# A change to a kernel

A Trainium2 kernel in Tile for eight cores. Each change is traced through the code before it is run; then its result is given, and at the end why.

## The inputs

From the reference program:

~~~python
kernel_name = 'mk_perceiver_d1_seqx_r2_ac9f15'
~~~

The reference program's inputs, by name, type and shape, before any split over the cores:

~~~text
x: bfloat16 [1, 256, 2048]
ctx_4096: bfloat16 [1, 25088, 2048]
L0_attn_Wq: bfloat16 [2048, 64, 32]
L0_attn_bq: bfloat16 [64, 32]
L0_attn_Wk: bfloat16 [2048, 64, 8]
L0_attn_bk: bfloat16 [64, 8]
L0_attn_Wv: bfloat16 [2048, 64, 8]
L0_attn_bv: bfloat16 [64, 8]
L0_ffn_W_base: bfloat16 [2048, 2048]
L0_ffn_b_base: bfloat16 [2048]
L0_ffn_W_gate: bfloat16 [8, 2048]
L0_ffn_A: bfloat16 [8, 16, 2048]
L0_ffn_B: bfloat16 [8, 2048, 16]
~~~

## The kernel

This version passes the check below.

~~~python
import concourse.bass as bass
import concourse.tile as tile
from concourse import mybir
bf = mybir.dt.bfloat16
f32 = mybir.dt.float32
u32 = mybir.dt.uint32
AF = mybir.ActivationFunctionType
ALU = mybir.AluOpType
AX = mybir.AxisListType
G8 = [list(range(8))]
ALL = ("core_a", "core_b", "hbm")
def input_shard_spec():
    return {
        "ctx_4096": (None, ALL, None),
        "L0_attn_Wq": (ALL, None, None),
        "L0_ffn_W_base": (ALL, None),
        "L0_ffn_b_base": (ALL,),
        "L0_ffn_B": (None, ALL, None),
    }
CT = 4096
T0 = 25 * CT
T1 = T0 + 9 * CT
QT = T1 + 8 * CT
P0O = QT + 32768
CONST = P0O + 4352
WC = 392
def kernel(tc, ins, outs):
    nc = tc.nc
    x, ctx = ins["x"], ins["ctx_4096"]
    Wq, bq = ins["L0_attn_Wq"], ins["L0_attn_bq"]
    Wk, bk = ins["L0_attn_Wk"], ins["L0_attn_bk"]
    Wv, bv = ins["L0_attn_Wv"], ins["L0_attn_bv"]
    Wb, bb = ins["L0_ffn_W_base"], ins["L0_ffn_b_base"]
    Wg, A, B = ins["L0_ffn_W_gate"], ins["L0_ffn_A"], ins["L0_ffn_B"]
    out = outs[0]
    wqs_loc = nc.dram_tensor("wqs_loc", [128, 1024], bf)
    wqs_all = nc.dram_tensor("wqs_all", [1024, 1024], bf)
    with tc.sbuf_pool(name="big", bufs=1) as sp, tc.psum_pool(name="ps", bufs=1) as pp, tc.manual_schedule(engines={mybir.EngineType.Activation, mybir.EngineType.Pool, mybir.EngineType.SP, mybir.EngineType.DVE, mybir.EngineType.PE}):
        cnt = [0]
        def st(shape, dt, off):
            cnt[0] += 1
            return sp.tile(shape, dt, name=f"s{cnt[0]}", offset=off)
        def pt(shape, dt, bank):
            cnt[0] += 1
            return pp.tile(shape, dt, name=f"p{cnt[0]}", offset=bank * 2048)
        coff = [CONST]
        def const(shape, dt):
            n = 1
            for s in shape[1:]:
                n *= s
            nb = n * mybir.dt.size(dt)
            o = coff[0]
            coff[0] += (nb + 31) // 32 * 32
            return st(shape, dt, o)
        ident = const([128, 128], bf)
        nc.gpsimd.memset(ident[:], 0.0)
        nc.gpsimd.affine_select(out=ident[:], in_=ident[:], pattern=[[-1, 128]], compare_op=ALU.not_equal,
                                fill=1.0, base=0, channel_multiplier=1)
        mask = const([128, 32], bf)
        with nc.allow_low_precision(reason="0/1 masks are exact in bf16"):
            nc.vector.tensor_reduce(out=mask[:], in_=ident[:].rearrange("p (c t) -> p t c", c=4), axis=AX.X, op=ALU.add)
        repi = const([128, 4, 32], bf)
        nc.vector.tensor_copy(repi[:], mask[:].unsqueeze(1).to_broadcast([128, 4, 32]))
        hm = const([128, 2], f32)
        nc.vector.tensor_reduce(out=hm[:, 0:1], in_=ident[:].rearrange("p (m h) -> p h m", h=2)[:, 0], axis=AX.X, op=ALU.add)
        nc.vector.tensor_scalar(out=hm[:, 1:2], in0=hm[:, 0:1], scalar1=-1.0, scalar2=1.0, op0=ALU.mult, op1=ALU.add)
        biasB = const([128, 3, 2, 64], f32)
        xmT = const([128, 16, 32], bf)
        xst = const([128, 2, 8], f32)
        mr = const([128, 2, 4], f32)
        la = const([128, 2, 4], f32)
        sm = const([128, 2, 16], f32)
        nc.scalar.activation(out=xst[:, 0, 7:8], in_=hm[:, 0:1], func=AF.Exp)
        xt = [st([128, 2048], bf, (18 + h) * CT) for h in range(2)]
        nc.sync.dma_start(out=xt[0][:], in_=x[0, 0:128, :])
        ct = [None] * 25
        def load_ctx(t):
            ct[t] = st([128, 2048], bf, t * CT)
            if t < 24:
                nc.sync.dma_start(out=ct[t][:], in_=ctx[0, t * 128:(t + 1) * 128, :])
            else:
                nc.sync.dma_start(out=ct[t][0:64, :], in_=ctx[0, 3072:3136, :])
        xo = st([32, 2048], bf, 17 * CT)
        sel = const([128, 16], bf)
        for t in (0, 1, 2, 3):
            load_ctx(t)
        nc.sync.dma_start(out=xt[1][:], in_=x[0, 128:256, :])
        for t in (4, 24, 5, 6, 7):
            load_ctx(t)
        pid = nc.sync.partition_id()
        nc.sync.dma_start(out=xo[:], in_=x[0, bass.ds(pid * 32, 32), :])
        nc.sync.dma_start(out=sel[:], in_=ident[:, bass.ds(pid * 16, 16)])
        for t in range(8, 17):
            load_ctx(t)
        def own_x_T(bank):
            ps = pt([128, 16, 32], bf, bank)
            for t in range(16):
                nc.tensor.transpose(ps[:, t, :], xo[:].rearrange("p (m t) -> p t m", t=16)[:, t], ident[0:32, 0:32])
            nc.scalar.copy(xmT[:], ps[:])
        def rsqrt(y, v, a, u):
            i32 = mybir.dt.int32
            cols = [slice(c, c + 1) for c in range(y.shape[1])]
            nc.vector.tensor_scalar(out=y.bitcast(i32), in0=v.bitcast(i32), scalar1=-0.5, scalar2=float(0x5F3759DF), op0=ALU.mult, op1=ALU.add)
            for k in cols:
                nc.vector.scalar_tensor_tensor(out=a[:, k], in0=y[:, k], scalar=v[:, k], in1=y[:, k], op0=ALU.mult, op1=ALU.mult)
            nc.vector.scalar_tensor_tensor(out=y, in0=a, scalar=-3.0, in1=y, op0=ALU.add, op1=ALU.mult)
            for k in cols:
                nc.vector.scalar_tensor_tensor(out=a[:, k], in0=y[:, k], scalar=v[:, k], in1=y[:, k], op0=ALU.mult, op1=ALU.mult)
            nc.vector.tensor_scalar(out=y, in0=y, scalar1=-0.01171875, scalar2=None, op0=ALU.mult)
            nc.vector.scalar_tensor_tensor(out=u, in0=a, scalar=-40.0 / 3, in1=a, op0=ALU.add, op1=ALU.mult)
            nc.vector.scalar_tensor_tensor(out=y, in0=u, scalar=80.0, in1=y, op0=ALU.add, op1=ALU.mult)
        qT = st([128, 2, 64, 128], bf, QT)
        scrs = [None, None]
        def x_sums(h):
            scr = scrs[h] = st([128, 2048], bf, (22 + h) * CT)
            s = xst[:, h]
            if h == 0:
                a, b = (1024, 2048)
                nc.vector.reduce_sum(out=s[:, 0:1], in_=xt[h][:, 0:a], axis=AX.X)
                nc.scalar.activation(out=scr[:, a:b], in_=xt[h][:, a:b], func=AF.Copy, accum_out=s[:, 1:2])
                nc.vector.tensor_tensor(out=s[:, 2:3], in0=s[:, 0:1], in1=s[:, 1:2], op=ALU.add)
            else:
                half = scr[:].bitcast(f32)
                nc.gpsimd.tensor_tensor(out=half, in0=xt[h][:, 0:1024], in1=xt[h][:, 1024:2048], op=ALU.add)
                nc.vector.reduce_sum(out=s[:, 2:3], in_=half, axis=AX.X)
            nc.vector.tensor_scalar(out=s[:, 2:3], in0=s[:, 2:3], scalar1=1.0 / 2048, scalar2=None, op0=ALU.mult)
        def x_center(h):
            nc.vector.tensor_scalar(out=xt[h][:], in0=xt[h][:], scalar1=xst[:, h, 2:3], scalar2=None, op0=ALU.subtract)
            xT = st([128, 1024], f32, (20 + h) * CT)
            nc.vector.transpose(xT[:], xt[h][:].bitcast(f32))
            return xT
        def x_var(h):
            scr = scrs[h]
            s = xst[:, h]
            nc.scalar.activation(out=scr[:], in_=xt[h][:], func=AF.Square, accum_out=s[:, 3:4])
        def x_rstd(h):
            s = xst[:, h]
            nc.vector.tensor_scalar(out=s[:, 4:5], in0=s[:, 3:4], scalar1=1.0 / 2048, scalar2=1e-5, op0=ALU.mult, op1=ALU.add)
            rsqrt(s[:, 6:7], s[:, 4:5], s[:, 0:1], s[:, 1:2])
            nc.vector.tensor_scalar(out=s[:, 7:8], in0=s[:, 6:7], scalar1=-1.0, scalar2=None, op0=ALU.mult)
        def q_half(h, c, k, xT, eng):
            ps = pt([128, 2, 512], f32, 4 + 2 * k)
            xb = xT[:].bitcast(bf)
            for i in range(2):
                r = slice(64 * k + 32 * i, 64 * k + 32 * i + 32)
                nc.tensor.matmul(ps[:, i, :], lhsT=repi[r].rearrange("p i a -> p (i a)"), rhs=xb[r, c * 512:(c + 1) * 512], start=True, stop=True)
            for i in range(2):
                o = qT[:, h, c * 16:(c + 1) * 16, 64 * k + 32 * i:64 * k + 32 * i + 32].rearrange("p (j e) b -> p j b e", e=2)
                src = ps[:, i, :].rearrange("p (j b e) -> p j b e", j=8, e=2)
                if eng is nc.scalar:
                    nc.scalar.copy(o, src)
                else:
                    eng.tensor_copy(o, src)
        blocks = [list(range(8)) + [24], list(range(8, 16)), [16] + list(range(18, 24)) + [17]]
        toff = [T0, T1, T0]
        T = [None] * 3
        P = [None] * 3
        poff = [P0O, T0 + 8 * CT, T1]
        def do_T(b, k):
            if T[b] is None:
                T[b] = st([128, len(blocks[b]), 2048], bf, toff[b])
            t = blocks[b][k]
            n = 64 if t == 24 else 128
            nc.vector.transpose(T[b][0:n, k, :].bitcast(f32), ct[t][0:n, :].bitcast(f32))
        units = {}
        def qk(b, h, je0, je1, t0=0, t1=9):
            if (b, h) not in units:
                units[b, h] = pt([128, 4, 512], f32, 4 * ((2 * b + h) % 2))
            ps = units[b, h]
            for je in range(je0, je1):
                j, e = je // 2, je % 2
                for i in range(4):
                    n = min(t1, 9 if (b == 0 and i < 2) else 8)
                    v = T[b][:].rearrange("p t (j b e) -> p t j b e", j=32, e=2)
                    nc.tensor.matmul(ps[:, i, t0 * 32:n * 32].rearrange("p (t b) -> p t b", b=32),
                                     lhsT=qT[32 * i:32 * i + 32, h, je, :],
                                     rhs=v[32 * i:32 * i + 32, t0:n, j, :, e],
                                     start=(je == 0 and t0 == 0), stop=(je == 63 and t1 == 9))
        def softmax(b, h):
            ps = units[b, h]
            if P[b] is None:
                nt = len(blocks[b])
                P[b] = st([128, 2, nt * 128 - (64 if b == 0 else 0)], bf, poff[b])
            s = sm[:, h]
            m = mr[:, h, b:b + 1]
            nc.vector.tensor_reduce(out=s[:, 0:1], in_=ps[:, :, 0:256], axis=AX.XY, op=ALU.max)
            if b == 0:
                nc.vector.tensor_reduce(out=s[:, 14:15], in_=ps[:, 0:2, 256:288], axis=AX.XY, op=ALU.max)
                nc.vector.tensor_tensor(out=s[:, 0:1], in0=s[:, 0:1], in1=s[:, 14:15], op=ALU.max)
                nc.vector.tensor_copy(m, s[:, 0:1])
            else:
                nc.vector.tensor_tensor(out=m, in0=mr[:, h, b - 1:b], in1=s[:, 0:1], op=ALU.max)
            nb = s[:, 1 + b:2 + b]
            nc.vector.tensor_tensor(out=nb, in0=m, in1=xst[:, h, 7:8], op=ALU.mult)
            rs = xst[:, h, 6:7]
            nc.scalar.activation(out=P[b][:, h, 0:1024].rearrange("p (t i b) -> p i t b", i=4, b=32),
                                 in_=ps[:, :, 0:256].rearrange("p i (t b) -> p i t b", b=32),
                                 func=AF.Exp, bias=nb, scale=rs, accum_out=la[:, h, b:b + 1])
            if b == 0:
                nc.scalar.activation(out=P[b][:, h, 1024:1088].rearrange("p (i b) -> p i b", i=2), in_=ps[:, 0:2, 256:288],
                                     func=AF.Exp, bias=nb, scale=rs, accum_out=s[:, 15:16])
        def tail_sum(h):
            nc.vector.tensor_tensor(out=la[:, h, 0:1], in0=la[:, h, 0:1], in1=sm[:, h, 15:16], op=ALU.add)
        x_sums(0)
        xT0 = x_center(0)
        x_var(0)
        for k in range(4):
            do_T(0, k)
        warm = pt([128, 512], f32, 0)
        def dummies():
            for n in (512, 256):
                nc.tensor.matmul(warm[:, 0:n], lhsT=ident[:], rhs=ct[0][:, 0:n], start=True, stop=True)
        x_sums(1)
        do_T(0, 8)
        xT1 = x_center(1)
        for k in (4, 5, 6, 7):
            do_T(0, k)
        for c in range(4):
            for k in range(2):
                q_half(0, c, k, xT0, nc.scalar)
                if c:
                    dummies()
        qk(0, 0, 0, 48, 0, 4)
        q_half(1, 0, 0, xT1, nc.scalar)
        q_half(1, 0, 1, xT1, nc.scalar)
        qk(0, 0, 48, 64, 0, 4)
        def prep_wq():
            wq = st([128, 2, 2048], bf, T1 + CT)
            qt = [st([128, 512], f32, T1 + 3 * CT + i * 2048) for i in range(2)]
            ws = st([128, 1024], bf, T1 + 7 * CT + 2048)
            for c in range(2):
                nc.sync.dma_start(out=wq[:, c], in_=Wq.rearrange("(p a) d h -> a p (d h)", a=2)[c])
            for c in range(2):
                v = wq[:, c].rearrange("p (x r) -> p x r", r=4)
                for k in range(2):
                    nc.gpsimd.tensor_tensor(out=qt[k][:], in0=v[:, :, 2 * k], in1=v[:, :, 2 * k + 1], op=ALU.add)
                nc.gpsimd.tensor_tensor(out=ws[:, c * 512:(c + 1) * 512], in0=qt[0][:], in1=qt[1][:], op=ALU.add)
            return ws
        def prep_bias():
            br = st([128, 3072], bf, T1 + 5 * CT)
            nc.sync.dma_start(out=br[:, 0:2048], in_=bq.rearrange("(o d) h -> o (d h)", o=1).to_broadcast([128, 2048]))
            nc.sync.dma_start(out=br[:, 2048:2560], in_=bk.rearrange("(o d) h -> o (d h)", o=1).to_broadcast([128, 512]))
            nc.sync.dma_start(out=br[:, 2560:3072], in_=bv.rearrange("(o d) h -> o (d h)", o=1).to_broadcast([128, 512]))
            q4 = br[:, 0:2048].rearrange("p (x r) -> p x r", r=4)
            qs = st([128, 512], f32, T1 + 6 * CT + 2048)
            q2 = st([128, 512], f32, T1 + 7 * CT)
            nc.gpsimd.tensor_tensor(out=qs[:], in0=q4[:, :, 0], in1=q4[:, :, 1], op=ALU.add)
            nc.gpsimd.tensor_tensor(out=q2[:], in0=q4[:, :, 2], in1=q4[:, :, 3], op=ALU.add)
            nc.gpsimd.tensor_tensor(out=qs[:], in0=qs[:], in1=q2[:], op=ALU.add)
            for s, src in ((0, qs[:]), (1, br[:, 2048:2560]), (2, br[:, 2560:3072])):
                for cg in range(4):
                    r = slice(32 * cg, 32 * cg + 32)
                    nc.gpsimd.tensor_copy(biasB[r, s], src[r].rearrange("p (d g) -> p g d", g=8)[:, 2 * cg:2 * cg + 2])
        for c in range(1, 4):
            for k in range(2):
                q_half(1, c, k, xT1, nc.vector if c == 3 else nc.scalar)
                qk(0, 0, 20 * c + 10 * k - 20, min(20 * c + 10 * k - 10, 64), 4, 9)
        qk(0, 0, 60, 64, 4, 9)
        x_rstd(0)
        do_T(1, 0)
        softmax(0, 0)
        for k in range(1, 8):
            do_T(1, k)
        x_var(1)
        for t in range(18, 24):
            load_ctx(t)
        qk(0, 1, 0, 64)
        x_rstd(1)
        tail_sum(0)
        softmax(0, 1)
        tail_sum(1)
        qk(1, 0, 0, 50)
        own_x_T(4)
        load_ctx(17)
        qk(1, 0, 50, 64)
        for k in range(4):
            do_T(2, k)
        softmax(1, 0)
        qk(1, 1, 0, 64)
        for k in range(4, 8):
            do_T(2, k)
        softmax(1, 1)
        ws = prep_wq()
        prep_bias()
        nc.sync.dma_start(out=wqs_loc[:], in_=ws[:])
        qk(2, 0, 0, 64)
        softmax(2, 0)
        al = const([128, 2, 4], f32)
        mlx = const([128, 2, 2], f32)
        PT = st([128, 25, 256], bf, T1 + CT)
        dgs = st([128, 2, 2, 128], bf, T1 + CT + 12800)
        def alphas(h):
            nc.scalar.activation(out=al[:, h, 0:2], in_=mr[:, h, 0:2], func=AF.Exp, bias=sm[:, h, 3:4], scale=xst[:, h, 6:7])
            for b in range(2):
                nc.vector.tensor_scalar(out=dgs[:, h, b], in0=ident[:], scalar1=al[:, h, b:b + 1], scalar2=None, op0=ALU.mult)
            nc.vector.tensor_tensor(out=sm[:, h, 8:10], in0=la[:, h, 0:2], in1=al[:, h, 0:2], op=ALU.mult)
            nc.vector.tensor_tensor(out=sm[:, h, 8:9], in0=sm[:, h, 8:9], in1=sm[:, h, 9:10], op=ALU.add)
            nc.vector.tensor_tensor(out=mlx[:, h, 1:2], in0=sm[:, h, 8:9], in1=la[:, h, 2:3], op=ALU.add)
            nc.vector.tensor_scalar(out=mlx[:, h, 0:1], in0=sm[:, h, 3:4], scalar1=-1.0, scalar2=None, op0=ALU.mult)
        order = [(b, k) for b in range(3) for k in range(8)] + [(0, 8)]
        def p_T(h, k, banks):
            grp = order[4 * k:4 * k + 4]
            ps = pt([128, 4, 128], f32, banks[k % len(banks)])
            m = 64 if len(grp) == 1 else 128
            for i, (b, kk) in enumerate(grp):
                nc.tensor.matmul(ps[0:m, i, :], lhsT=P[b][:, h, kk * 128:kk * 128 + m],
                                 rhs=ident[:] if b == 2 else dgs[:, h, b], start=True, stop=True)
            n = len(grp)
            o = PT[0:m, 4 * k:4 * k + n, h * 128:(h + 1) * 128]
            if k % 2 == 0:
                nc.vector.tensor_copy(o, ps[0:m, 0:n, :])
            else:
                nc.scalar.copy(o, ps[0:m, 0:n, :])
        qk(2, 1, 0, 24)
        alphas(0)
        with tc.collective(replica_groups=G8, shared_outs=[wqs_all[:]], sems=1) as cc:
            inc = cc.remote_dma_broadcast_einops(wqs_all[:].rearrange("a b -> (a b)"), wqs_loc[:].rearrange("a b -> (a b)"),
                                                 remote_sem=cc.sems[0], repeat="R c -> S (R c)")
            cc.wait_inc(cc.sems[0], inc, acquire=[wqs_all[:]])
        qk(2, 1, 24, 43)
        for k in range(7):
            p_T(0, k, [0, 1, 2, 3])
            qk(2, 1, 43 + 3 * k, 46 + 3 * k)
        softmax(2, 1)
        alphas(1)
        mla = const([128, 8, 4], f32)
        with tc.collective(replica_groups=G8, shared_outs=[mla[:]], sems=1) as cc:
            inc = cc.remote_dma_broadcast_einops(mla[:], mlx[:].rearrange("p h k -> p (h k)"), remote_sem=cc.sems[0],
                                                 repeat="R p f -> S p R f")
            cc.wait_inc(cc.sems[0], inc, acquire=[mla[:]])
        ct_t = [ct[blocks[b][k]] for (b, k) in order]
        acc = {}
        def pv(t, lo, hi, n0=0, n1=25):
            if t not in acc:
                acc[t] = pt([128, 256], f32, t % 4)
            for n in range(n0, n1):
                m = 64 if n == 24 else 128
                nc.tensor.matmul(acc[t][:, lo:hi], lhsT=ct_t[n][0:m].rearrange("k (m t) -> k t m", t=16)[:, t],
                                 rhs=PT[0:m, n, lo:hi], start=(n == 0), stop=(n == 24))
        pv(0, 0, 128)
        pv(1, 0, 128)
        pv(2, 0, 128)
        for k in range(7):
            p_T(1, k, [4, 5, 6, 7])
            pv(3, 0, 128, 4 * k, min(4 * k + 4, 25))
        pv(0, 128, 256)
        pv(1, 128, 256)
        mo = [P0O + 512]
        def misc(shape, dt):
            n = mybir.dt.size(dt)
            for v in shape[1:]:
                n *= v
            o = mo[0]
            mo[0] += (n + 31) // 32 * 32
            assert mo[0] <= CONST
            return st(shape, dt, o)
        gs = misc([128, 2, 24], f32)
        ones = misc([128, 128], f32)
        send = [misc([128, 8, 32], bf) for _ in range(3)]
        dgf = misc([128, 2, 128], f32)
        nc.gpsimd.memset(ones[:], 1.0 / 2048)
        maskf = misc([128, 32], f32)
        nc.vector.tensor_copy(maskf[:], mask[:])
        onesb = misc([128, 32], bf)
        nc.gpsimd.memset(onesb[:], 1.0)
        ones1 = misc([1, 128], bf)
        nc.gpsimd.memset(ones1[:], 1.0)
        mv = mla[:].rearrange("p r (h k) -> p h k r", h=2)
        nc.vector.tensor_reduce(out=gs[:, :, 0], in_=mv[:, :, 0], axis=AX.X, op=ALU.max)
        nc.vector.tensor_scalar(out=gs[:, :, 1], in0=gs[:, :, 0], scalar1=-1.0, scalar2=None, op0=ALU.mult)
        for h in range(2):
            nc.scalar.activation(out=gs[:, h, 2:10], in_=mv[:, h, 0], func=AF.Exp, bias=gs[:, h, 1:2])
            nc.scalar.activation(out=gs[:, h, 20:21], in_=mlx[:, h, 0:1], func=AF.Exp, bias=gs[:, h, 1:2])
        nc.vector.tensor_tensor(out=gs[:, :, 10:18], in0=gs[:, :, 2:10], in1=mv[:, :, 1], op=ALU.mult)
        nc.vector.tensor_reduce(out=gs[:, :, 18], in_=gs[:, :, 10:18], axis=AX.X, op=ALU.add)
        nc.vector.reciprocal(out=gs[:, :, 19], in_=gs[:, :, 18])
        nc.vector.tensor_scalar(out=gs[:, :, 20], in0=gs[:, :, 20], scalar1=2048.0, scalar2=None, op0=ALU.mult)
        nc.vector.tensor_tensor(out=gs[:, :, 21], in0=gs[:, :, 20], in1=gs[:, :, 19], op=ALU.mult)
        for h in range(2):
            nc.vector.tensor_scalar(out=dgf[:, h], in0=ident[:], scalar1=gs[:, h, 21:22], scalar2=None, op0=ALU.mult)
        gps = pt([128, 256], f32, 4)
        nc.tensor.matmul(gps[:], lhsT=ones[:], rhs=dgf[:].rearrange("p h q -> p (h q)"), start=True, stop=True)
        pv(2, 128, 256)
        pv(3, 128, 256)
        W = st([128, 3, 16, 512], bf, T1 + CT + 12800)
        bo = [T0]
        def phb(shape, dt, at=None):
            n = mybir.dt.size(dt)
            for v in shape[1:]:
                n *= v
            o = bo[0] if at is None else at
            if at is None:
                bo[0] += (n + 31) // 32 * 32
                assert bo[0] <= T1 + CT
            return st(shape, dt, o)
        recvs = [phb([128, 3, 8, 32], bf) for _ in range(5)] + [phb([128, 1, 8, 32], bf)]
        xs = phb([128, 2, 32], f32)
        def recv(t):
            return recvs[t // 3][:, t % 3]
        x1all = phb([128, 16, 8, 32], bf)
        G = phb([128, 256], f32)
        x12 = phb([128, 16, 2, 32], f32)
        x1b = phb([128, 16, 32], bf)
        SG = bo[0]
        nc.vector.tensor_copy(G[:], gps[:])
        wbn = phb([128, 3, 2048], bf)
        gn = phb([8, 2048], bf)
        bn = phb([128, 2, 8, 16], bf)
        fs = {}
        def loads(t):
            q = nc.scalar
            if t == 0:
                for c in range(2):
                    q.dma_start(out=wbn[:, c], in_=Wb[128 * c:128 * c + 128, :])
            elif t == 1:
                q.dma_start(out=wbn[:, 2], in_=A.rearrange("e r f -> (e r) f"))
                q.dma_start(out=gn[:], in_=Wg[:, :])
                for c in range(2):
                    q.dma_start(out=bn[:, c], in_=B[:, c * 128:(c + 1) * 128, :].rearrange("e p r -> p e r"))
            elif t < 10:
                s, c = 1 + (t - 2) // 4, slice(4 * ((t - 2) % 4), 4 * ((t - 2) % 4) + 4)
                q.dma_start(out=W[:, s, c], in_=(Wk, Wv)[s - 1].rearrange("(p t) d g -> p t (d g)", t=16)[:, c])
            elif t < 14:
                c = slice(4 * (t - 10), 4 * (t - 10) + 4)
                q.dma_start(out=W[:, 0, c],
                            in_=wqs_all[:].rearrange("a b -> (a b)").rearrange("(p t c) -> p t c", t=16, c=512)[:, c])
        def wsums(t):
            if t not in (4, 7, 10, 13):
                return
            c = (t - 4) // 3
            src = wbn[:, c] if c < 3 else gn[:]
            o = fs[c] = phb([128 if c < 3 else 8, 5, 128], bf, T0 + 1536 * c)
            with nc.allow_low_precision(reason="sums of 4 and 16 bf16 weights, accumulated in fp32"):
                nc.vector.tensor_reduce(out=o[:, 0:4], in_=src.rearrange("p (m g r) -> p g m r", g=4, r=4), axis=AX.X, op=ALU.add)
                nc.vector.tensor_reduce(out=o[:, 4], in_=o[:, 0:4].rearrange("p g m -> p m g"), axis=AX.X, op=ALU.add)
        stp = pt([128, 2, 32], f32, 5)
        def evac(t):
            nc.vector.tensor_tensor(out=send[t % 3][:].rearrange("p s t -> p (s t)"), in0=acc[t][:], in1=G[:], op=ALU.mult)
        def combine(t):
            a = x12[:, t, 0]
            nc.vector.tensor_reduce(out=a, in_=recv(t).rearrange("p r t -> p t r"), axis=AX.X, op=ALU.add)
            nc.vector.tensor_tensor(out=a, in0=a, in1=xmT[:, t], op=ALU.add)
            if t == 15:
                nc.vector.tensor_tensor(out=x12[:, t, 1], in0=a, in1=a, op=ALU.mult)
            nc.scalar.copy(x1b[:, t], a)
            if t < 15:
                nc.scalar.activation(out=x12[:, t, 1], in_=a, func=AF.Square)
        def accum(t):
            if t == 1:
                nc.vector.tensor_tensor(out=xs[:], in0=x12[:, 0], in1=x12[:, 1], op=ALU.add)
            elif t > 1:
                nc.vector.tensor_tensor(out=xs[:], in0=xs[:], in1=x12[:, t], op=ALU.add)
        def stats(src, first):
            nc.tensor.matmul(stp[:].rearrange("p a t -> p (a t)"), lhsT=ones[:], rhs=src.rearrange("p a t -> p (a t)"),
                             start=first, stop=not first)
        pj = pt([128, 3, 2, 64], f32, 6)
        cs = pt([128, 3, 2, 64], f32, 7)
        def proj(dst, src, t):
            for cg in range(4):
                nc.tensor.matmul(dst[32 * cg:32 * cg + 32], lhsT=src,
                                 rhs=W[:, :, t].rearrange("p s (d g) -> p s g d", g=8)[:, :, 2 * cg:2 * cg + 2],
                                 start=(t == 0), stop=(t == 15), tile_position=(0, 32 * cg))
        def bc_x1(cc, t, sem):
            return cc.remote_dma_broadcast_einops(x1all[:, t], x1b[:, t], remote_sem=sem, repeat="R p t -> S p R t")
        with tc.collective(replica_groups=G8, shared_outs=[r[:] for r in recvs] + [x1all[:]], sems=18) as cc:
            agi = 0
            for t in range(16):
                if t >= 4:
                    pv(t, 0, 256)
                evac(t)
                inc = cc.remote_dma_broadcast_einops(recv(t), send[t % 3][:], remote_sem=cc.sems[t],
                                                     rearrange="R p S f -> S p R f")
                cc.wait_inc(cc.sems[t], inc, acquire=[recv(t)])
                if t >= 1:
                    combine(t - 1)
                    agi += bc_x1(cc, t - 1, cc.sems[16])
                loads(t)
                wsums(t)
                if t >= 2:
                    accum(t - 2)
            accum(14)
            combine(15)
            cc.wait_inc(cc.sems[16], agi, acquire=[x1all[:, 0:15]])
            inc = bc_x1(cc, 15, cc.sems[17])
            cc.wait_inc(cc.sems[17], inc, acquire=[x1all[:, 15:16]])
        for t in range(13):
            proj(cs, onesb[:], t)
        stats(xs[:], True)
        stats(x12[:, 15], False)
        for t in range(13, 16):
            proj(cs, onesb[:], t)
        for t in range(16):
            proj(pj, x1b[:, t], t)
        fo = [0]
        def tmp(shape, dt):
            n = mybir.dt.size(dt)
            for v in shape[1:]:
                n *= v
            o = fo[0]
            fo[0] += (n + 31) // 32 * 32
            assert fo[0] <= T0
            return st(shape, dt, o)
        bbr = tmp([1, 256], bf)
        nc.sync.dma_start(out=bbr[:], in_=bb.rearrange("(o f) -> o f", o=1))
        wt = tmp([128, 16, WC], bf)
        wsum = tmp([128, 6, WC], bf)
        bt = tmp([128, 256], bf)
        def ffn_T(k, bank):
            ps = pt([128, 2, WC], bf, bank)
            n = 2 if k < 10 else 1
            for i in range(n):
                t = 2 * k + i
                for c in range(3):
                    src = wbn[:, c].rearrange("p (m t) -> p t m", t=16)[:, t] if k < 8 else fs[c][:, t - 16]
                    nc.tensor.transpose(ps[:, i, c * 128:(c + 1) * 128], src, ident[:])
                src = gn[:].rearrange("p (m t) -> p t m", t=16)[:, t] if k < 8 else fs[3][:, t - 16]
                nc.tensor.transpose(ps[:, i, 384:392], src, ident[0:8, 0:8])
            o = wt[:, 2 * k:2 * k + n] if k < 8 else wsum[:, 2 * k - 16:2 * k - 16 + n]
            nc.scalar.copy(o, ps[:, 0:n])
        st1 = tmp([128, 2, 32], f32)
        s1 = tmp([128, 8], f32)
        st2 = tmp([128, 2, 32], f32)
        for a in range(2):
            nc.vector.scalar_tensor_tensor(out=st1[:, a], in0=stp[:, a], scalar=1.0, in1=maskf[:], op0=ALU.mult, op1=ALU.mult,
                                           accum_out=s1[:, a:a + 1])
        nc.vector.tensor_scalar(out=s1[:, 2:3], in0=s1[:, 0:1], scalar1=-1.0, scalar2=None, op0=ALU.mult)
        nc.vector.scalar_tensor_tensor(out=s1[:, 3:4], in0=s1[:, 0:1], scalar=s1[:, 2:3], in1=s1[:, 1:2], op0=ALU.mult, op1=ALU.add)
        nc.vector.tensor_scalar(out=s1[:, 4:5], in0=s1[:, 3:4], scalar1=1e-5, scalar2=None, op0=ALU.add)
        rsqrt(s1[:, 5:6], s1[:, 4:5], s1[:, 6:7], s1[:, 7:8])
        csb = tmp([128, 3, 2, 64], f32)
        nc.scalar.copy(csb[:], cs[:])
        nc.scalar.mul(st2[:], stp[:], 16.0)
        yf = tmp([128, 3, 2, 64], f32)
        QK = tmp([128, 2, 2, 64], bf)
        Vd = tmp([128, 2, 2, 64], bf)
        def fix(a, b):
            nc.vector.scalar_tensor_tensor(out=yf[:, a:b], in0=csb[:, a:b], scalar=s1[:, 2:3], in1=pj[:, a:b], op0=ALU.mult, op1=ALU.add)
            nc.vector.scalar_tensor_tensor(out=QK[:] if a == 0 else Vd[:, :, 0], in0=yf[:, a:b] if a == 0 else yf[:, 2],
                                           scalar=s1[:, 5:6], in1=biasB[:, a:b] if a == 0 else biasB[:, 2],
                                           op0=ALU.mult, op1=ALU.add)
        Qm = tmp([128, 2, 32, 64], bf)
        def qmask(t0, t1, eng):
            if eng is nc.scalar:
                for t in range(t0, t1):
                    eng.activation(out=Qm[:, :, t], in_=QK[:, 0], func=AF.Copy, scale=maskf[:, t:t + 1])
            else:
                n = t1 - t0
                eng.tensor_tensor(out=Qm[:, :, t0:t1], in0=QK[:, 0].unsqueeze(2).to_broadcast([128, 2, n, 64]),
                                  in1=mask[:, t0:t1].unsqueeze(1).unsqueeze(3).to_broadcast([128, 2, n, 64]), op=ALU.mult)
        fix(0, 2)
        qmask(0, 8, nc.vector)
        qmask(22, 32, nc.gpsimd)
        qmask(18, 22, nc.scalar)
        qmask(8, 18, nc.vector)
        fix(2, 3)
        nc.gpsimd.tensor_copy(Vd[:, :, 1], Vd[:, :, 0])
        VT1 = tmp([128, 9, 32], bf)
        nc.gpsimd.memset(VT1[:, 8], 1.0)
        S = [pt([128, 8, 64], f32, 2), pt([128, 8, 64], f32, 3)]
        smx = tmp([128, 16], f32)
        Sx = tmp([128, 16, 64], f32)
        Pa = tmp([128, 16, 64], bf)
        PTm = tmp([128, 8, 256], bf)
        def scores(c):
            for pr in range(8):
                for g in range(2):
                    p = 8 * c + pr
                    nc.tensor.matmul(S[c][:, pr], lhsT=Qm[:, g, 2 * p:2 * p + 2].rearrange("p t d -> p (t d)"), rhs=QK[:, 1, g],
                                     start=(g == 0), stop=(g == 1))
        def smax(c):
            r = slice(8 * c, 8 * c + 8)
            nc.vector.tensor_reduce(out=smx[:, r], in_=S[c][:], axis=AX.X, op=ALU.max)
            nc.vector.tensor_tensor(out=Sx[:, r], in0=S[c][:], in1=smx[:, r].unsqueeze(2).to_broadcast([128, 8, 64]), op=ALU.subtract)
            nc.scalar.activation(out=Pa[:, r], in_=Sx[:, r], func=AF.Exp, scale=0.125)
        def p_trans(k):
            ps = pt([128, 2, 256], f32, k)
            for i in range(2):
                q = 2 * k + i
                nc.tensor.matmul(ps[:, i].rearrange("p (m u) -> p m u", u=2), lhsT=Pa[:, 2 * q:2 * q + 2].rearrange("p a e -> p (a e)"),
                                 rhs=ident[:].unsqueeze(2).to_broadcast([128, 128, 2]), start=True, stop=True)
            nc.vector.tensor_copy(PTm[:, 2 * k:2 * k + 2], ps[:])
        fa = pt([128, 2, 256], f32, 4)
        hp = pt([32, 136], f32, 7)
        def ffn_a(lhs, rhs, first, last=False):
            for h in range(2):
                nc.tensor.matmul(fa[:, h], lhsT=lhs[:, 4 * h:4 * h + 4].rearrange("p r t -> p (r t)"), rhs=rhs[:, 0:256],
                                 start=first and h == 0, stop=last and h == 1)
        def ffn_h(lhs, rhs, first, last):
            nc.tensor.matmul(hp[:], lhsT=lhs, rhs=rhs[:, 256:392], start=first, stop=last)
        def ffn_x(t0, t1):
            for t in range(t0, t1):
                ffn_a(x1all[:, t], wt[:, t], t == 0)
        for k in range(5):
            ffn_T(k, (4, 5, 7, 0, 1)[k])
        warm2 = pt([128, 512], f32, 3)
        for k in range(7):
            nc.tensor.matmul(warm2[:], lhsT=ident[:], rhs=wbn[:, 0, 512 * (k % 4):512 * (k % 4) + 512], start=True, stop=True)
        scores(0)
        scores(1)
        vps = pt([128, 2, 128], bf, 6)
        for g in range(2):
            nc.tensor.transpose(vps[:, g], Vd[:, g].rearrange("p u e -> p (u e)"), ident[:])
        smax(0)
        ffn_T(5, 4)
        ffn_T(6, 5)
        smax(1)
        p_trans(0)
        p_trans(1)
        nc.vector.tensor_copy(VT1[:, 0:8].rearrange("p (c g) t -> p g c t", g=2), vps[:].rearrange("p g (c t) -> p g c t", t=32))
        ffn_T(7, 7)
        bps = pt([128, 256], bf, 6)
        for c in range(2):
            nc.tensor.transpose(bps[:, c * 128:(c + 1) * 128], bn[:, c].rearrange("p e r -> p (e r)"), ident[:])
        ffn_T(8, 4)
        p_trans(2)
        p_trans(3)
        ffn_T(9, 5)
        ffn_T(10, 7)
        nc.scalar.copy(bt[:], bps[:])
        ffn_x(0, 2)
        O = [pt([128, 16, 9], f32, 0), pt([128, 16, 9], f32, 1)]
        for q in range(8):
            for t2 in range(2):
                for hf in range(2):
                    nc.tensor.matmul(O[hf][:, 2 * q + t2], lhsT=PTm[64 * hf:64 * hf + 64, q, t2 * 128:t2 * 128 + 128],
                                     rhs=VT1[64 * hf:64 * hf + 64, :, 4 * q + 2 * hf + t2], start=True, stop=True)
        rec = tmp([128, 2, 16], f32)
        Oa = tmp([128, 2, 16, 4], f32)
        us = tmp([128, 4, 2, 32], f32)
        Ob = tmp([128, 4, 32], f32)
        pay = tmp([128, 4, 32], bf)
        pst = tmp([128, 2, 32], f32)
        nmo = tmp([128, 32], bf)
        Oall = tmp([128, 4, 8, 32], bf)
        sall = tmp([128, 2, 8, 32], f32)
        nm = tmp([128, 8, 32], bf)
        xr = tmp([128, 4, 32], f32)
        nc.gpsimd.tensor_tensor(out=xr[:], in0=x12[:, 0:16:4, 0], in1=x12[:, 1:16:4, 0], op=ALU.add)
        for k in (2, 3):
            nc.gpsimd.tensor_tensor(out=xr[:], in0=xr[:], in1=x12[:, k:16:4, 0], op=ALU.add)
        nc.gpsimd.tensor_scalar(out=xr[:], in0=xr[:], scalar1=2.0, scalar2=None, op0=ALU.mult)
        io = tmp([32, 8], f32)
        for e in range(8):
            nc.gpsimd.memset(io[:, e:e + 1], float(e))
        for hf in range(2):
            nc.vector.reciprocal(out=rec[:, hf], in_=O[hf][:, :, 8])
        for hf in range(2):
            nc.vector.tensor_scalar(out=Oa[:, hf], in0=O[hf][:, :, 0:4], scalar1=hm[:, 0:1], scalar2=None, op0=ALU.mult)
        for hf in range(2):
            nc.vector.scalar_tensor_tensor(out=Oa[:, hf], in0=O[hf][:, :, 4:8], scalar=hm[:, 1:2], in1=Oa[:, hf], op0=ALU.mult, op1=ALU.add)
        for hf in range(2):
            nc.vector.tensor_tensor(out=Ob[:].rearrange("p g (q f u) -> p f g q u", q=8, f=2)[:, hf],
                                    in0=Oa[:, hf].rearrange("p (q u) g -> p g q u", u=2),
                                    in1=rec[:, hf].rearrange("p (q u) -> p q u", u=2).unsqueeze(1).to_broadcast([128, 4, 8, 2]), op=ALU.mult)
        nc.vector.tensor_copy(pay[:], Ob[:])
        nc.vector.scalar_tensor_tensor(out=us[:, :, 1], in0=Ob[:], scalar=4.0, in1=xr[:], op0=ALU.mult, op1=ALU.add)
        nc.scalar.mul(us[:, :, 0], Ob[:], 4.0)
        nc.vector.tensor_tensor(out=us[:, :, 1], in0=us[:, :, 1], in1=Ob[:], op=ALU.mult)
        ur = tmp([128, 2, 32], f32)
        nc.vector.tensor_reduce(out=ur[:], in_=us[:].rearrange("p g a t -> p a t g"), axis=AX.X, op=ALU.add)
        sp2 = pt([128, 2, 32], f32, 5)
        for t in range(16):
            ffn_h(x1b[:, t], wt[:, t], t == 0, False)
        nc.tensor.matmul(sp2[:].rearrange("p a t -> p (a t)"), lhsT=ones[:], rhs=st2[:].rearrange("p a t -> p (a t)"), start=True, stop=False)
        nc.tensor.matmul(sp2[:].rearrange("p a t -> p (a t)"), lhsT=ones[:], rhs=ur[:].rearrange("p a t -> p (a t)"), start=False, stop=True)
        for g in range(4):
            ffn_h(pay[:, g], wsum[:, g], False, False)
        m2 = tmp([128, 32], f32)
        sc = tmp([32, 32], f32)
        s3 = tmp([32, 8], f32)
        nc.vector.tensor_scalar(out=pst[:, 0], in0=sp2[:, 0], scalar1=-1.0, scalar2=None, op0=ALU.mult)
        nc.vector.tensor_copy(nmo[:], pst[:, 0])
        nc.vector.tensor_tensor(out=m2[:], in0=pst[:, 0], in1=pst[:, 0], op=ALU.mult)
        nc.vector.scalar_tensor_tensor(out=pst[:, 1], in0=sp2[:, 1], scalar=1e-5, in1=m2[:], op0=ALU.add, op1=ALU.subtract)
        ffn_h(nmo[:], wsum[:, 4], False, True)
        ffn_x(2, 16)
        nc.vector.scalar_tensor_tensor(out=sc[:], in0=pst[0:32, 1], scalar=1.0, in1=maskf[0:32], op0=ALU.mult, op1=ALU.mult, accum_out=s3[:, 0:1])
        rsqrt(s3[:, 1:2], s3[:, 0:1], s3[:, 2:3], s3[:, 3:4])
        hwa = tmp([128, 8, 32], bf)
        hwT = tmp([128, 32], bf)
        ga = tmp([32, 16], f32)
        gi = tmp([32, 8], u32)
        gx = tmp([32, 2], f32)
        gr = tmp([32, 2, 8], f32)
        gd = tmp([32, 8], f32)
        hw = tmp([32, 8, 16], bf)
        with tc.collective(replica_groups=G8, shared_outs=[Oall[:], sall[:], hwa[:]], sems=3) as cc:
            inc = cc.remote_dma_broadcast_einops(Oall[:], pay[:], remote_sem=cc.sems[0], repeat="R p g t -> S p g R t")
            cc.wait_inc(cc.sems[0], inc, acquire=[Oall[:]])
            inc = cc.remote_dma_broadcast_einops(sall[:], pst[:], remote_sem=cc.sems[1], repeat="R p g t -> S p g R t")
            cc.wait_inc(cc.sems[1], inc, acquire=[sall[:]])
            nc.vector.tensor_copy(ga[:, 0:8], hp[:, 128:136])
            nc.vector.max(out=ga[:, 8:16], in_=ga[:, 0:8])
            nc.vector.tensor_tensor(out=gd[:, 0:1], in0=ga[:, 9:10], in1=ga[:, 8:9], op=ALU.subtract)
            nc.scalar.activation(out=gd[:, 1:2], in_=gd[:, 0:1], func=AF.Exp, scale=s3[:, 1:2])
            nc.vector.max_index(out=gi[:], in_max=ga[:, 8:16], in_values=ga[:, 0:8])
            nc.vector.tensor_copy(gx[:], gi[:, 0:2])
            nc.vector.tensor_scalar(out=gr[:, 0], in0=io[:], scalar1=gx[:, 0:1], scalar2=None, op0=ALU.is_equal)
            nc.vector.tensor_scalar(out=gr[:, 1], in0=io[:], scalar1=gx[:, 1:2], scalar2=gd[:, 1:2], op0=ALU.is_equal, op1=ALU.mult)
            nc.vector.tensor_scalar(out=gd[:, 2:3], in0=gd[:, 1:2], scalar1=1.0, scalar2=None, op0=ALU.add)
            nc.vector.tensor_tensor(out=gr[:, 0], in0=gr[:, 0], in1=gr[:, 1], op=ALU.add)
            nc.vector.reciprocal(out=gd[:, 3:4], in_=gd[:, 2:3])
            nc.vector.tensor_scalar(out=gr[:, 0], in0=gr[:, 0], scalar1=s3[:, 1:2], scalar2=None, op0=ALU.mult)
            nc.vector.scalar_tensor_tensor(out=hw[:], in0=hp[:, 0:128].rearrange("p (e r) -> p e r", r=16), scalar=gd[:, 3:4],
                                           in1=gr[:, 0].unsqueeze(2).to_broadcast([32, 8, 16]), op0=ALU.mult, op1=ALU.mult)
            rsp = pt([128, 2], f32, 2)
            for h in range(2):
                nc.tensor.matmul(rsp[:, h:h + 1], lhsT=sall[0:1, 1, 4 * h:4 * h + 4].rearrange("p r t -> p (r t)"), rhs=maskf[0:1, 0:1],
                                 start=True, stop=True)
            hwp = pt([128, 32], bf, 3)
            nc.tensor.transpose(hwp[:], hw[:].rearrange("p e r -> p (e r)"), ident[0:32, 0:32])
            rp = pt([128, 2, 256], f32, 6)
            for h in range(2):
                nc.tensor.matmul(rp[:, h], lhsT=ones1[:], rhs=bbr[:], start=(h == 0), stop=False)
                for t in range(16):
                    nc.tensor.matmul(rp[:, h].rearrange("p (m t) -> p t m", t=16)[:, t],
                                     lhsT=x1all[:, t, 4 * h:4 * h + 4].rearrange("p r t -> p (r t)"), rhs=sel[:], start=False, stop=False)
            for g in range(4):
                ffn_a(Oall[:, g], wsum[:, g], False)
            nc.vector.tensor_copy(hwT[:], hwp[:])
            inc = cc.remote_dma_broadcast_einops(hwa[:], hwT[:], remote_sem=cc.sems[2], repeat="R p t -> S p R t")
            cc.wait_inc(cc.sems[2], inc, acquire=[hwa[:]])
        nc.vector.tensor_copy(nm[:], sall[:, 0])
        ffn_a(nm[:], wsum[:, 4], False, True)
        for h in range(2):
            for g in range(4):
                nc.tensor.matmul(rp[:, h].rearrange("p (m g r) -> p g m r", g=4, r=4)[:, g],
                                 lhsT=Oall[:, g, 4 * h:4 * h + 4].rearrange("p r t -> p (r t)"),
                                 rhs=sel[:].unsqueeze(2).to_broadcast([128, 16, 4]), start=False, stop=False)
        rsw = tmp([128, 4, 2], f32)
        rs2 = rsw[:, 3]
        fs_ = tmp([128, 2, 256], f32)
        nc.vector.tensor_copy(rsw[:, 0], rsp[:])
        rsqrt(rs2, rsw[:, 0], rsw[:, 1], rsw[:, 2])
        for h in range(2):
            nc.scalar.activation(out=fs_[:, h], in_=fa[:, h], func=AF.Copy, scale=rs2[:, h:h + 1])
        for h in range(2):
            nc.tensor.matmul(rp[:, h], lhsT=hwa[:, 4 * h:4 * h + 4].rearrange("p r t -> p (r t)"), rhs=bt[:], start=False, stop=(h == 1))
        fin = [tmp([128, 256], bf) for _ in range(2)]
        og = [tmp([128, 8, 256], bf) for _ in range(2)]
        with tc.collective(replica_groups=G8, shared_outs=[og[0][:], og[1][:]], sems=2) as cc:
            for h in range(2):
                nc.vector.tensor_tensor(out=fin[h][:], in0=rp[:, h], in1=fs_[:, h], op=ALU.add)
                inc = cc.remote_dma_broadcast_einops(og[h][:], fin[h][:], remote_sem=cc.sems[h], repeat="R p f -> S p R f")
                cc.wait_inc(cc.sems[h], inc, acquire=[og[h][:]])
        for h in range(2):
            nc.sync.dma_start(out=out[0, 128 * h:128 * h + 128, :], in_=og[h][:].rearrange("p r f -> p (r f)"))
~~~

## The check

Each version is built for the chip and then run in the instruction-level simulator with its race detector on. The run must end, and the outputs must be finite and agree with the reference within bounds. A version can fail by a data race, a semaphore race, a deadlock, NaN or inf, wrong values, a read of memory that it has not written, or a refusal by the build. The simulator fills memory that was never written with NaN and refuses most reads of bytes that still belong to an earlier tile. Tile gives a tile its slot at its first write; tiles of one tag take their slots in the order in which the code first writes them, while other ready work may be reordered; a deadlock over slots is found when the kernel is built.

## Change 1, to the kernel above

~~~diff
--- before.py
+++ after.py
@@ -138,7 +138,7 @@
             nc.vector.tensor_scalar(out=s[:, 4:5], in0=s[:, 3:4], scalar1=1.0 / 2048, scalar2=1e-5, op0=ALU.mult, op1=ALU.add)
             rsqrt(s[:, 6:7], s[:, 4:5], s[:, 0:1], s[:, 1:2])
             nc.vector.tensor_scalar(out=s[:, 7:8], in0=s[:, 6:7], scalar1=-1.0, scalar2=None, op0=ALU.mult)
-        def q_half(h, c, k, xT, eng):
+        def q_half(h, c, k, xT, engs):
             ps = pt([128, 2, 512], f32, 4 + 2 * k)
             xb = xT[:].bitcast(bf)
             for i in range(2):
@@ -147,10 +147,10 @@
             for i in range(2):
                 o = qT[:, h, c * 16:(c + 1) * 16, 64 * k + 32 * i:64 * k + 32 * i + 32].rearrange("p (j e) b -> p j b e", e=2)
                 src = ps[:, i, :].rearrange("p (j b e) -> p j b e", j=8, e=2)
-                if eng is nc.scalar:
+                if engs[i] is nc.scalar:
                     nc.scalar.copy(o, src)
                 else:
-                    eng.tensor_copy(o, src)
+                    engs[i].tensor_copy(o, src)
         blocks = [list(range(8)) + [24], list(range(8, 16)), [16] + list(range(18, 24)) + [17]]
         toff = [T0, T1, T0]
         T = [None] * 3
@@ -210,20 +210,33 @@
         def dummies():
             for n in (512, 256):
                 nc.tensor.matmul(warm[:, 0:n], lhsT=ident[:], rhs=ct[0][:, 0:n], start=True, stop=True)
+        SS = SG = (nc.scalar, nc.scalar)
+        for k in range(2):
+            q_half(0, 0, k, xT0, (SS, SG)[k])
+        for k in range(2):
+            q_half(0, 1, k, xT0, (SS, SG)[k])
+            dummies()
         x_sums(1)
+        for k in range(2):
+            q_half(0, 2, k, xT0, SS)
+            dummies()
         do_T(0, 8)
         xT1 = x_center(1)
         for k in (4, 5, 6, 7):
             do_T(0, k)
-        for c in range(4):
-            for k in range(2):
-                q_half(0, c, k, xT0, nc.scalar)
-                if c:
-                    dummies()
-        qk(0, 0, 0, 48, 0, 4)
-        q_half(1, 0, 0, xT1, nc.scalar)
-        q_half(1, 0, 1, xT1, nc.scalar)
-        qk(0, 0, 48, 64, 0, 4)
+        x_rstd(0)
+        q_half(0, 3, 0, xT0, SS)
+        qk(0, 0, 0, 16, 0, 4)
+        q_half(0, 3, 1, xT0, SG)
+        qk(0, 0, 16, 32, 0, 4)
+        q_half(1, 0, 0, xT1, SS)
+        qk(0, 0, 32, 44, 0, 4)
+        q_half(1, 0, 1, xT1, SS)
+        qk(0, 0, 44, 56, 0, 4)
+        q_half(1, 1, 0, xT1, SS)
+        qk(0, 0, 56, 64, 0, 4)
+        q_half(1, 1, 1, xT1, SS)
+        qk(0, 0, 0, 12, 4, 9)
         def prep_wq():
             wq = st([128, 2, 2048], bf, T1 + CT)
             qt = [st([128, 512], f32, T1 + 3 * CT + i * 2048) for i in range(2)]
@@ -251,17 +264,22 @@
                 for cg in range(4):
                     r = slice(32 * cg, 32 * cg + 32)
                     nc.gpsimd.tensor_copy(biasB[r, s], src[r].rearrange("p (d g) -> p g d", g=8)[:, 2 * cg:2 * cg + 2])
-        for c in range(1, 4):
-            for k in range(2):
-                q_half(1, c, k, xT1, nc.vector if c == 3 else nc.scalar)
-                qk(0, 0, 20 * c + 10 * k - 20, min(20 * c + 10 * k - 10, 64), 4, 9)
-        qk(0, 0, 60, 64, 4, 9)
-        x_rstd(0)
         do_T(1, 0)
+        VV = (nc.vector, nc.vector)
+        q_half(1, 2, 0, xT1, SS)
+        qk(0, 0, 12, 24, 4, 9)
+        q_half(1, 2, 1, xT1, SS)
+        qk(0, 0, 24, 36, 4, 9)
+        do_T(1, 1)
+        q_half(1, 3, 0, xT1, VV)
+        qk(0, 0, 36, 48, 4, 9)
+        q_half(1, 3, 1, xT1, (nc.scalar, nc.vector))
+        qk(0, 0, 48, 64, 4, 9)
+        x_var(1)
+        do_T(1, 2)
         softmax(0, 0)
-        for k in range(1, 8):
+        for k in range(3, 8):
             do_T(1, k)
-        x_var(1)
         for t in range(18, 24):
             load_ctx(t)
         qk(0, 1, 0, 64)
~~~

### Trace

1. The hunks, in order.
 - `q_half` takes a pair `engs`, indexed by `i`; PSUM tile at bank `4 + 2 * k`, two banks.
 - The evacuation picks `engs[i]`; it writes `qT[:, h, c*16:(c+1)*16, 64k+32i : +32]`.
 - The h=0 projections for c=0..2 move ahead of or around `x_sums(1)`; `dummies()` (bank 0) goes with c=1 and c=2 only; `x_rstd(0)` moves up; `qk(0, 0, ...)` over t 0..4 is split and interleaved with `q_half(0, 3, ·)`, `q_half(1, 0, ·)`, `q_half(1, 1, ·)`; then `qk(0, 0, 0, 12, 4, 9)`.
 - The c loop for h=1 is unrolled for c=2 and 3; `do_T(1, 0)`, `do_T(1, 1)`, `do_T(1, 2)` are interleaved; `x_var(1)` moves before `softmax(0, 0)`; the remaining loop is `range(3, 8)`.

2. Names. `SS = SG = (nc.scalar, nc.scalar)` and `VV` are bound before use. `SG` is rebound far below by `SG = bo[0]`, an integer. Does any caller read it after that? The last use as a pair is `q_half(0, 3, 1, xT0, SG)`, long before, and `q_half` receives it as an argument rather than as a closure. Every `q_half` call passes a pair, either `SS`, `SG`, `VV`, `(SS, SG)[k]` or the literal `(nc.scalar, nc.vector)`. No old single-engine call remains.

3. Coverage of `qT`. For h=0 the calls are (c,k) = (0,0),(0,1),(1,0),(1,1),(2,0),(2,1),(3,0),(3,1); all eight. For h=1: (0,0),(0,1),(1,0),(1,1),(2,0),(2,1),(3,0),(3,1); all eight.

4. Does any `qk` read `qT` before it is written? The operand is `lhsT=qT[32 * i:32 * i + 32, h, je, :]`, all 128 columns, so both k of c = je//16 are needed. First trip: `qk(0, 0, 0, 16, 0, 4)` needs c=0, traced well before. `16, 32` needs c=1 and `32, 44` needs c=2. The middle call `44, 56` needs c=2 (44..47) and c=3 (48..55); `q_half(0, 3, 1, xT0, SG)` stands three lines above. Last, `56, 64` needs c=3. The t 4..9 calls reread the same h=0 slices. `qk(0, 1, 0, 64)` comes after `q_half(1, 3, 1, ...)`. All reads follow their writes in code, and Tile makes the semaphores from the access history.

5. The sum in `units[0, 0]`. For t 0..4 the ranges 0-16, 16-32, 32-44, 44-56, 56-64 cover 0..63 once. For t 4..9 they are 0-12, 12-24, 24-36, 36-48, 48-64; again once each. `start=(je == 0 and t0 == 0)` fires once per bank i, on columns 0:128. The Trainium skill's PSUM page says this clears the written bits of the whole bank on the written quadrants, so the first t 4..9 matmul at je=0 finds its columns 128:288 clear and overwrites. No second start follows, so the t 0..4 partial survives. `stop` comes at je=63 with t1=9, in the last call.

6. `T[0]` for those reads. t 0..3 come from `do_T(0, 0..3)`, ahead of everything changed. t 4..7 and slot 8 come from `do_T(0, 8)` and the loop over 4..7, traced before `qk(0, 0, 0, 12, 4, 9)`. Slot 8 has 64 partitions written, and `n = min(t1, 9 if (b == 0 and i < 2) else 8)` reads it only for i=0,1, rows 0..63. No unwritten row is touched.

7. `warm` in bank 0. Could a dummy now land on live scores? The dummies follow (1,0),(1,1),(2,0),(2,1) only; the first write to `units[0, 0]`, banks 0-3, is at `qk(0, 0, 0, 16, 0, 4)`, after the last of them. `warm` thus has no access after its bytes pass on. The dummies read `ct[0]`, which `do_T(0, 0)` also needed.

8. PSUM banks under split engines. In `q_half(1, 3, 1, xT1, (nc.scalar, nc.vector))` i=0 is bank 6, read by ScalarE, and i=1 is bank 7, read by VectorE. The PSUM page makes a collision a matter of the same bank and quadrant, so these may overlap. `q_half(1, 3, 0, xT1, VV)` reads banks 4, 5 on VectorE while ScalarE may still read 6, 7 from (1,2,1): also apart. The next tenant of 4-7 is `units[0, 1]`; its first write waits on the release of the earlier tiles, which depends on all accessors, both engines included. The two outputs are disjoint columns of `qT`. VectorE and ScalarE may both read PSUM and write bf16 SBUF.

9. `x_rstd(0)` moved up on VectorE. It reads `s[:, 3:4]`, written by `x_var(0)` on ScalarE, traced earlier. Its scratch, `s[:, 0:1]` and `s[:, 1:2]`, was last read by `x_sums(0)`. `softmax(0, 0)` reads columns 6 and 7, written before it. `x_sums(1)` uses `xst[:, 1]`, other columns.

10. `x_var(1)` moved before `softmax(0, 0)`. It reads `xt[1]` after `x_center(1)` and overwrites `scrs[1]`, last read by the reduction in `x_sums(1)`, also earlier. `x_rstd(1)` still comes after `qk(0, 1, 0, 64)`. `load_ctx(18..23)` reuses offsets 18*CT..23*CT: xt, xT0, xT1 and both scratches. Their last readers, `q_half(1, 3, 1, ...)` and `x_var(1)`, both stand above that loop, so no late access reaches released bytes.

11. Can the in-order queues cross? VectorE: `x_sums(1)`, `do_T(0, 8)`, `x_center(1)`, `do_T(0, 4..7)`, `x_rstd(0)`, `do_T(1, 0)`, `do_T(1, 1)`, the VV copies, the i=1 copy of `q_half(1, 3, 1, ...)`, `do_T(1, 2)`. The VV copies wait for TensorE's (1,3,0), which waits for earlier `qk` calls and ScalarE copies of (1,2,0) for banks 4, 5. Those ScalarE copies need only earlier TensorE work. TensorE's h=1 matmuls need `x_center(1)`, already earlier on VectorE. Every wait points backwards in the trace. `x_sums(1)` needs GpSimd's add, which needs only the x load.

12. `T[1]` at T1, first written by `do_T(1, 0)`, is 8*CT long and ends at `QT = T1 + 8 * CT`. `ct[8]`..`ct[10]` are loaded by `for t in range(8, 17)`. `do_T(1, ·)` covers 0, 1, 2 and 3..7, once each, before `qk(1, 0, 0, 50)`.

13. Weighing. The change is a reordering with the same set of operations apart from two fewer dummy pairs. The riskiest new access is the mixed evacuation of banks 6 and 7 by two engines, closed by `ps[:, i, :]` giving each its own bank; next is `qk(0, 0, 44, 56, 0, 4)`, closed by `q_half(0, 3, 1, xT0, SG)` above it. No fault was found; the forecast is a pass.

Verdict before the run: it passes the check (chance of passing: 93 in 100).

### Result

The version passed the check.

## Why change 1 passed

A near version was refused by the build:

~~~text
ValueError: I-192 (InstTensorCopy): ins[0], tensor 'p39_188', is in PSUM, which the Pool engine (nc.gpsimd) cannot read or write, and the compiler refuses it. Issue this instruction on nc.vector or nc.scalar, or give it a tensor in SBUF
~~~

From that version to this one:

~~~diff
--- before.py
+++ after.py
@@ -211,5 +211,5 @@
             for n in (512, 256):
                 nc.tensor.matmul(warm[:, 0:n], lhsT=ident[:], rhs=ct[0][:, 0:n], start=True, stop=True)
-        SS, SG = (nc.scalar, nc.scalar), (nc.scalar, nc.gpsimd)
+        SS = SG = (nc.scalar, nc.scalar)
         for k in range(2):
             q_half(0, 0, k, xT0, (SS, SG)[k])
~~~

The easiest place to break was the engine given to each half of the evacuation. In `q_half` the source is `src = ps[:, i, :]`, and `ps` is a `pt` tile, so it lies in PSUM. `engs[i]` now decides who reads it, and any engine other than `nc.scalar` goes through `engs[i].tensor_copy(o, src)`.

The line that keeps it right is `SS = SG = (nc.scalar, nc.scalar)`. With `VV` and the literal `(nc.scalar, nc.vector)`, only ScalarE and VectorE ever read these tiles.

The near version had `SG` as `(nc.scalar, nc.gpsimd)`. That reaches `q_half(0, 0, 1, ...)` and `q_half(0, 1, 1, ...)` through `(SS, SG)[k]`, and `q_half(0, 3, 1, xT0, SG)` directly; each would issue its `i = 1` copy on GpSimd with a PSUM input. The build refused `I-192`, an `InstTensorCopy` reading `p39_188`. The message names no call, but `cnt` numbers every tile, and the thirty-ninth is the `ps` of `q_half(0, 0, 1, ...)`, the first of the three.

The rule that decides the case is that GpSimd cannot access PSUM. It comes from the message, and the Trainium skill's PSUM page states the same. The run that passed was in the simulator; a chip run is not run.

The trace in hindsight. The forecast was right. Step 2, quoting the pairs, with step 8's "VectorE and ScalarE may both read PSUM", decides it; neither names GpSimd as the excluded engine.

Step 4 is false: "stands three lines above". `q_half(0, 3, 1, xT0, SG)` stands five lines above `qk(0, 0, 44, 56, 0, 4)`.

Step 13 is false: "the same set of operations apart from two fewer dummy pairs". The `dummies()` calls do fall from six to four, but the `i = 0` copy of `q_half(1, 3, 1, ...)` also moves from VectorE to ScalarE.

The pass settles, for the simulator, the split accumulation of step 5 and the queue order of step 11.

To carry over. When a change lets a parameter choose the engine of a copy, list every engine that each call can pass and check it against the memory of the operands: a PSUM source admits only VectorE or ScalarE here.
